# A change to a kernel

A Trainium2 kernel in raw Bass. Each change is traced through the code before it is run; then its result is given, and at the end why.

## The inputs

From the reference program:

~~~python
kernel_name = 'mk_adj_preln_d1_adj_r2_a94aad'
_drawn_inputs = setup_inputs
def setup_inputs(seed: int=0):
    np.random.seed(seed)
    _w = jnp.asarray
    def _rec_inputs():
        import jax
        import jax.numpy as jnp
        _gk = jax.random.key(seed)
        x = 7.22e-05 + 1 * jax.random.normal(jax.random.fold_in(_gk, 1), (8, 1024, 512), jnp.float32)
        _a = jax.random.bernoulli(jax.random.fold_in(_gk, 2), 0.015625, (8, 1024, 1024))
        _a = jnp.logical_or(_a, jnp.swapaxes(_a, -1, -2))
        _a = jnp.logical_or(_a, jnp.eye(1024, dtype=bool))
        _af = _a.astype(jnp.float32)
        _af = _af * jax.random.uniform(jax.random.fold_in(_gk, 3), (8, 1024, 1024), jnp.float32, 0.05, 4.42607)
        adj = _af
        return (x, adj)
    x, adj = _rec_inputs()
    def _L0_gnn_setup():
        import jax, jax.numpy as jnp
        import numpy as np
        NUM_HEADS = 16
        key = jax.random.key(seed)
        ks = jax.random.split(key, 7)
        B, N, D = (16, 256, 512)
        return {'x': jax.random.normal(ks[0], (B, N, D), dtype=jnp.float32), 'spatial_encoding': jax.random.normal(ks[1], (B, N, N), dtype=jnp.float32), 'edge_encoding': jax.random.normal(ks[2], (B, N, N), dtype=jnp.float32), 'Wq': jax.random.normal(ks[3], (D, D), dtype=jnp.float32) * D ** (-0.5), 'Wk': jax.random.normal(ks[4], (D, D), dtype=jnp.float32) * D ** (-0.5), 'Wv': jax.random.normal(ks[5], (D, D), dtype=jnp.float32) * D ** (-0.5), 'Wo': jax.random.normal(ks[6], (D, D), dtype=jnp.float32) * D ** (-0.5)}
    _L0_gnn_all = _L0_gnn_setup()
    _L0_gnn_in = {k: v for k, v in _L0_gnn_all.items() if k in ('Wq', 'Wk', 'Wv', 'Wo')}
    del _L0_gnn_all
    return {'x': x, 'adj': adj, 'L0_gnn_Wq': _L0_gnn_in['Wq'], 'L0_gnn_Wk': _L0_gnn_in['Wk'], 'L0_gnn_Wv': _L0_gnn_in['Wv'], 'L0_gnn_Wo': _L0_gnn_in['Wo']}
def setup_inputs(seed=0):
    import zlib
    import numpy as np
    out = dict(_drawn_inputs(seed))
    spreads = {}
    factors = {'L0_gnn_Wq': 3.331, 'L0_gnn_Wk': 3.282}
    for name, (base, spread) in spreads.items():
        noise = np.random.default_rng([zlib.crc32(name.encode()), seed]).standard_normal(out[name].shape)
        drawn = base * np.exp(spread * noise) if base else spread * noise
        out[name] = jnp.asarray(drawn.astype(out[name].dtype))
    for name, factor in factors.items():
        out[name] = (out[name] * factor).astype(out[name].dtype)
    return out
~~~

## The kernel

This version passes the check below.

~~~python
from contextlib import ExitStack
import numpy as np
import concourse.bass as bass
from concourse import mybir
ALU = mybir.AluOpType
ACT = mybir.ActivationFunctionType
AX = mybir.AxisListType
F32 = mybir.dt.float32
F32R = mybir.dt.float32r
I32 = mybir.dt.int32
P = 128
B, N, D, HEADS = 8, 1024, 512, 16
HD = D // HEADS
HPG = P // HD
G = HEADS // HPG
NT = N // P
MC = N // P
DC = D // P
HALF = N // 2
UPG = NT * HPG
U = G * UPG
PAIR = 2 * HPG
NP = U // PAIR
LEAF = 64
EPS = 1e-5
NEWTON = 3
RSQRT_BITS = float(0x5F3759DF)
QSCALE = float(D) ** -0.5 / 2.0
HI, LO = 0, 1
PRODUCTS = ((HI, HI), (HI, LO), (LO, HI))
PROJECT = ((2, "k", 0), (5, "k", 1), (18, "q", 0), (21, "q", 1),
           (23, "v", 0), (25, "vt", 0), (27, "v", 1), (29, "vt", 1))
SIDE = [(g * UPG + s, kind, g + 1, i) for g in range(G - 1) for s, kind, i in PROJECT]
LAST = (G - 1) * UPG
SIDE += [(LAST + 2 * t, "ln", G, t) for t in range(NT)]
SIDE += [(LAST + s, kind, G, i) for s, kind, i in (
    (15, "out", 0), (17, "k", 0), (18, "out", 1), (19, "k", 1), (21, "q", 0), (23, "q", 1),
    (25, "out", 2), (26, "out", 3), (30, "out", 4), (31, "out", 5))]
SIDE += [(U, kind, G, i) for kind, i in (
    ("v", 0), ("vt", 0), ("v", 1), ("vt", 1), ("out", 6), ("out", 7))]
SIDE += [(PAIR * (n + 1), "r", 0, n) for n in range(NP)]
SIDE.sort(key=lambda s: (s[0], s[1] != "r"))
FIRST = [(0, "ln", 0, t) for t in range(NT)] + [(0, kind, 0, i) for _, kind, i in PROJECT]
SPLIT = ("k", "q", "ln")
N_SIDE, N_FIRST = len(SIDE), len(FIRST)
N_SPLIT = sum(s[1] in SPLIT for s in SIDE)
N_FIRST_SPLIT = sum(s[1] in SPLIT for s in FIRST)
STACKS = 4 * HPG
def at_slot(slot):
    for n, (at, kind, g, i) in enumerate(SIDE):
        if at == slot:
            yield n, sum(t[1] in SPLIT for t in SIDE[:n]), kind, g, i
def first_pieces():
    for n, (_, kind, g, i) in enumerate(FIRST):
        yield n, sum(t[1] in SPLIT for t in FIRST[:n]), kind, g, i
def number(kind, g, i):
    return next(n for n, s in enumerate(SIDE) if s[1:] == (kind, g, i))
def unit(u):
    g, s = divmod(u, UPG)
    return g, s // HPG, s % HPG
WEIGHTS = ("k", "q", "v")
def weight_load(kind, g):
    return len(WEIGHTS) * g + WEIGHTS.index(kind)
def adj_attention_block(nc, x, adj, wq, wk, wv, wo, y):
    with ExitStack() as ctx:
        def sb(name, shape, dt=F32):
            return ctx.enter_context(nc.sbuf_tensor(name, shape, dt))
        def sem(name):
            return ctx.enter_context(nc.semaphore(name))
        w_split = nc.dram_tensor("w_split", [3, G, P, 2 * DC * P], F32, kind="Internal").ap()
        o_split = nc.dram_tensor("o_split", [2, G, P, N], F32, kind="Internal").ap()
        ident = sb("ident", [P, P])
        hT = [sb("hT_hi", [P, DC, N], F32R), sb("hT_lo", [P, DC, N], F32R)]
        w_proj = sb("w_proj", [P, 2, 2, DC, P], F32R)
        w_out = sb("w_out", [P, 2, DC, D], F32R)
        qf = sb("qf", [P, 2, HALF], F32R)
        kf = sb("kf", [P, 2, HALF], F32R)
        vTh = sb("vTh", [P, HALF])
        q_stack = sb("q_stack", [P, HPG, N], F32R)
        k_stack = sb("k_stack", [P, 2, HPG, N], F32R)
        v_sb = sb("v_sb", [P, 2, MC, P])
        adj_sb = sb("adj_sb", [P, 2, N])
        neg_a = sb("neg_a", [P, 2, N])
        prob = sb("prob", [P, 2, N])
        probT = sb("probT", [P, HPG, MC, 2 * P])
        x_ln = sb("x_ln", [P, 2, D])
        x_res = sb("x_res", [P, 2, D])
        o_norm = sb("o_norm", [P, 2 * P])
        recT = sb("recT", [P, 2 * P])
        o_hl = sb("o_hl", [P, 2, 2 * P], F32R)
        o_in = sb("o_in", [P, 2, 2, G, P], F32R)
        tree = sb("tree", [P, 512 + 256 + 128])
        leaf = sb("leaf", [P, 2, PAIR, LEAF])
        neg_max = sb("neg_max", [P, 2, PAIR])
        neg_sum = sb("neg_sum", [P, PAIR])
        nonzero = sb("nonzero", [P, PAIR])
        rec_sum = sb("rec_sum", [P, PAIR])
        rec = sb("rec", [P, PAIR])
        row_sum = sb("row_sum", [P, 2, PAIR])
        rec_rep = sb("rec_rep", [P, 2, HPG, HD])
        bn = sb("bn", [P, 6])
        mean_var = sb("mean_var", [P, 2])
        var_eps, rstd, newton = sb("var_eps", [P, 1]), sb("rstd", [P, 1]), sb("newton", [P, 1])
        ps = ctx.enter_context(nc.psum_tensor("ps", [P, 8, HALF], F32))
        side = ps[:, 7, :]
        heads_out = ps[:, 6, 0:2 * P]
        s_apart = sem("waits_carried_apart")
        s_zero, s_ident = sem("ident_zeroed"), sem("ident_ready")
        s_wload = [sem(f"weights_loaded_{i}") for i in range(4)]
        s_wt, s_whi, s_wlo = sem("weights_turned"), sem("weights_hi"), sem("weights_lo")
        s_wst = sem("weights_stored")
        s_adj = [sem("adj_loaded_0"), sem("adj_loaded_1")]
        s_x = [sem("x_ln_loaded_0"), sem("x_ln_loaded_1")]
        s_xr = [sem("x_res_loaded_0"), sem("x_res_loaded_1")]
        s_wp = [sem("w_proj_loaded_0"), sem("w_proj_loaded_1")]
        s_oin = [sem("o_in_loaded_0"), sem("o_in_loaded_1")]
        s_kst = sem("k_stacked")
        s_qst = [sem("q_stacked_0"), sem("q_stacked_1")]
        s_qk, s_max, s_exp = sem("scores_ready"), sem("max_ready"), sem("probs_ready")
        s_tree1, s_leaf = sem("scores_read_by_gpsimd"), sem("leaf_ready")
        s_tree = sem("tree_step")
        s_turn = sem("probs_turned")
        s_copy = [sem("first_half_copied"), sem("second_half_copied")]
        s_rr, s_rstep = sem("rec_rep_ready"), sem("rec_step")
        s_pv = sem("heads_ready")
        s_norm, s_ohi, s_olo = sem("o_norm_ready"), sem("o_hi_ready"), sem("o_lo_ready")
        s_ost = sem("o_stored")
        s_piece, s_hi, s_evac = sem("piece_ready"), sem("piece_hi"), sem("piece_evacuated")
        s_bn, s_mv, s_ve, s_guess = sem("bn_ready"), sem("mean_var_ready"), sem("var_eps_ready"), sem("rstd_guessed")
        s_newton, s_xn = sem("newton_step"), sem("xn_ready")
        s_y = [sem("y_stored_0"), sem("y_stored_1")]
        w_dram = (wk, wq, wv, wo)
        w_stage = [hT[0][:].rearrange("p c (h e) -> p (c h) e", h=2), hT[1][:].rearrange("p c (h e) -> p (c h) e", h=2),
                   k_stack[:, 0].rearrange("p c (h e) -> p (c h) e", h=2), w_out[:].rearrange("p s c e -> p (s c) e")]
        w_raw = probT[:].rearrange("p h c n -> p (h c n)").rearrange("p (w o d) -> p w o d", w=4, o=DC)
        block = ctx.enter_context(nc.Block())
        def pieces_before(b):
            return 0 if b is None else N_FIRST + b * N_SIDE
        def splits_before(b):
            return 0 if b is None else N_FIRST_SPLIT + b * N_SPLIT
        def groups_before(b):
            return 0 if b is None else b * G
        def norms_before(b):
            return 0 if b is None else NT + b * NT
        def apart(eng):
            eng.sem_inc(s_apart, 1)
        @block.sync
        def _(sp):
            def load_weights(load):
                g, which = divmod(load, len(WEIGHTS))
                sp.dma_start(w_proj[:, load % 2].rearrange("p s c e -> p (s c e)").bitcast(F32),
                             w_split[which, g % G]).then_inc(s_wp[load % 2], 16)
            def stack(kind, g, half):
                cols = slice(half * HALF, (half + 1) * HALF)
                for h in range(HPG):
                    dims = slice(h * HD, (h + 1) * HD)
                    for r in range(4):
                        rows = slice(r * HD, (r + 1) * HD)
                        if kind == "k":
                            sp.dma_start(k_stack[rows, g % 2, h, cols].bitcast(F32),
                                         kf[dims, r % 2, :].bitcast(F32)).then_inc(s_kst, 16)
                        else:
                            sp.dma_start(q_stack[rows, h, cols].bitcast(F32),
                                         qf[dims, r // 2, :].bitcast(F32)).then_inc(s_qst[half], 16)
            def load_x(b, t):
                sp.dma_start(x_ln[:, t % 2, :], x[b, t * P:(t + 1) * P, :]).then_inc(s_x[t % 2], 16)
            def load_adj(b, t):
                sp.dma_start(adj_sb[:, t % 2, :], adj[b, t * P:(t + 1) * P, :]).then_inc(s_adj[t % 2], 16)
            def store_heads(b, n):
                cols = slice((n % 4) * 2 * P, (n % 4 + 1) * 2 * P)
                sp.wait_ge(s_ohi, b * NP + n + 1)
                apart(sp)
                sp.wait_ge(s_olo, b * NP + n + 1)
                apart(sp)
                sp.dma_start(o_split[:, n // 4, :, cols].rearrange("s p n -> p s n"),
                             o_hl[:].bitcast(F32)).then_inc(s_ost, 16)
            def load_out_inputs(b, t):
                rows = slice(t * P, (t + 1) * P)
                if t >= 2:
                    sp.wait_ge(s_y[t % 2], 16 * (b * (NT // 2) + t // 2))
                    apart(sp)
                sp.dma_start(x_res[:, t % 2, :], x[b, rows, :]).then_inc(s_xr[t % 2], 16)
                sp.wait_ge(s_ost, 16 * (b * NP + (G - 1) * 4 + t // 2 + 1))
                apart(sp)
                for part in (HI, LO):
                    sp.dma_start(o_in[:, t % 2, part].bitcast(F32), o_split[part, :, :, rows].rearrange("g p n -> p g n")
                                 ).then_inc(s_oin[t % 2], 16)
            def after_piece(b, xb, n, kind, g, i):
                done = pieces_before(b) + n + 1
                if kind == "ln" and i + 2 < NT:
                    sp.wait_ge(s_piece, done)
                    apart(sp)
                    load_x(xb, i + 2)
                if kind == "k" or (kind == "q" and (i == 0 or b is None)):
                    if b is not None and kind == "q":
                        sp.wait_ge(s_qk, b * U + (g - 1) * UPG + UPG // 2)
                        apart(sp)
                    sp.wait_ge(s_evac, done)
                    apart(sp)
                    stack(kind, g, i)
                if kind in WEIGHTS and i == 1:
                    sp.wait_ge(s_piece, done)
                    apart(sp)
                    load_weights(weight_load(kind, g) + 2)
                if kind == "out":
                    sp.wait_ge(s_evac, done)
                    apart(sp)
                    sp.dma_start(y[b, i * P:(i + 1) * P, :], x_res[:, i % 2, :]).then_inc(s_y[i % 2], 16)
            for i, w in enumerate(w_dram):
                sp.dma_start(w_raw[:, i], w.rearrange("(o p) d -> p o d", p=P)).then_inc(s_wload[i], 16)
            load_x(0, 0)
            load_x(0, 1)
            load_adj(0, 0)
            for i in range(len(WEIGHTS)):
                sp.wait_ge(s_whi, DC * (i + 1))
                sp.wait_ge(s_wlo, DC * (i + 1))
                for g in range(G):
                    sp.dma_start(w_split[i, g].rearrange("p (s e) -> p s e", e=P),
                                 w_stage[i][:, :, g * P:(g + 1) * P].bitcast(F32)).then_inc(s_wst, 16)
            sp.wait_ge(s_wst, 16 * len(WEIGHTS) * G)
            load_weights(0)
            load_weights(1)
            for n, _, kind, g, i in first_pieces():
                after_piece(None, 0, n, kind, g, i)
            with sp.Fori(0, B) as b:
                nb = (b + 1) % B
                for u in range(U):
                    g, s = divmod(u, UPG)
                    if s % HPG == 0:
                        t = u // HPG + 1
                        if u:
                            sp.wait_ge(s_max, b * U + u)
                            apart(sp)
                        load_adj(b if t < NT * G else nb, t % NT)
                    if u > 0:
                        for n, _, kind, pg, i in at_slot(u - 1):
                            after_piece(b, nb, n, kind, pg, i)
                    if s == UPG - 1:
                        sp.wait_ge(s_qk, b * U + (g + 1) * UPG)
                        apart(sp)
                        sp.wait_ge(s_evac, pieces_before(b) + number("q", g + 1, 1) + 1)
                        apart(sp)
                        stack("q", g + 1, 1)
                    if u >= PAIR + 3 and (u - 3) % PAIR == 0:
                        store_heads(b, (u - 3) // PAIR - 1)
                    if u in (LAST - 4, LAST - 3):
                        load_x(nb, u - LAST + 4)
                    for t, at in ((0, 12), (1, 12), (2, 20), (3, 21), (4, 28), (5, 29)):
                        if u == LAST + at:
                            load_out_inputs(b, t)
                for n, _, kind, pg, i in at_slot(U - 1):
                    after_piece(b, nb, n, kind, pg, i)
                store_heads(b, NP - 1)
                load_out_inputs(b, NT - 2)
                load_out_inputs(b, NT - 1)
                for n, _, kind, pg, i in at_slot(U):
                    after_piece(b, nb, n, kind, pg, i)
                for i in range(2):
                    sp.wait_ge(s_y[i], 16 * (b * (NT // 2) + NT // 2))
                    apart(sp)
            for i in range(2):
                sp.wait_ge(s_y[i], 16 * B * NT // 2)
                apart(sp)
                sp.wait_ge(s_wp[i], 16 * (B * G * len(WEIGHTS) // 2 + (3 if i == 0 else 2)))
                apart(sp)
            sp.wait_ge(s_adj[0], 16 * (B * G * NT // 2 + 1))
            apart(sp)
        @block.gpsimd
        def _(pool):
            def rstd_of(k):
                pool.wait_ge(s_guess, k + 1)
                for step in range(NEWTON):
                    done = (k * NEWTON + step) * 4
                    pool.tensor_tensor(newton[:], rstd[:], rstd[:], ALU.mult).then_inc(s_newton, 1)
                    pool.wait_ge(s_newton, done + 1)
                    pool.tensor_tensor(newton[:], newton[:], var_eps[:], ALU.mult).then_inc(s_newton, 1)
                    pool.wait_ge(s_newton, done + 2)
                    apart(pool)
                    pool.tensor_scalar(newton[:], newton[:], -0.5, 1.5, ALU.mult, ALU.add).then_inc(s_newton, 1)
                    pool.wait_ge(s_newton, done + 3)
                    pool.tensor_tensor(rstd[:], rstd[:], newton[:], ALU.mult).then_inc(s_newton, 1)
                    if step + 1 < NEWTON:
                        pool.wait_ge(s_newton, done + 4)
            pool.memset(ident[:], 0.0).then_inc(s_zero, 1)
            pool.wait_ge(s_zero, 1)
            pool.affine_select(out=ident[:], in_=ident[:], compare_op=ALU.not_equal, fill=1.0, base=0,
                               pattern=[[-1, P]], channel_multiplier=1).then_inc(s_ident, 1)
            for t in range(NT):
                rstd_of(t)
            with pool.Fori(0, B) as b:
                for u in range(U):
                    n = u // PAIR
                    done = b * U + u
                    pool.wait_ge(s_max, done + 1)
                    pool.tensor_tensor(tree[:, 0:512], neg_a[:, u % 2, 0:512], neg_a[:, u % 2, 512:1024],
                                       ALU.add).then_inc(s_tree1, 1)
                    pool.wait_ge(s_tree1, done + 1)
                    pool.tensor_tensor(tree[:, 512:768], tree[:, 0:256], tree[:, 256:512],
                                       ALU.add).then_inc(s_tree, 1)
                    pool.wait_ge(s_tree, done * 2 + 1)
                    pool.tensor_tensor(tree[:, 768:896], tree[:, 512:640], tree[:, 640:768],
                                       ALU.add).then_inc(s_tree, 1)
                    pool.wait_ge(s_tree, done * 2 + 2)
                    pool.tensor_tensor(leaf[:, n % 2, u % PAIR, :], tree[:, 768:832], tree[:, 832:896],
                                       ALU.add).then_inc(s_leaf, 1)
                    if u >= LAST - 1 and (u - LAST) % 2 and (u - LAST + 1) // 2 < NT:
                        rstd_of(norms_before(b) + (u - LAST + 1) // 2)
        @block.tensor
        def _(pe):
            def scores(b, u):
                g, t, h = unit(u)
                if u >= 2:
                    pe.wait_ge(s_max, b * U + u - 1)
                if u % UPG == 0:
                    pe.wait_ge(s_kst, 16 * 2 * STACKS * (b * G + g + 1))
                    pe.wait_ge(s_qst[0], 16 * STACKS * (b * G + g + 1))
                if u % UPG == UPG // 2:
                    pe.wait_ge(s_qst[1], 16 * STACKS * (b * G + g + 1))
                for half in range(2):
                    mm = pe.matmul(ps[:, 2 * (u % 2) + half, :], q_stack[:, h, t * P:(t + 1) * P],
                                   k_stack[:, g % 2, h, half * HALF:(half + 1) * HALF], start=True, stop=True)
                mm.then_inc(s_qk, 1)
            def turn_probs(b, u):
                pe.wait_ge(s_exp, b * U + u + 1)
                for half in range(2):
                    if u:
                        pe.wait_ge(s_copy[half], b * U + u)
                    for c in range(4):
                        mm = pe.transpose(ps[:, 4 + half, c * P:(c + 1) * P],
                                          prob[:, u % 2, (4 * half + c) * P:(4 * half + c + 1) * P], ident[:])
                    mm.then_inc(s_turn, 1)
            def times_v(b, n):
                g = n // 4
                if n:
                    pe.wait_ge(s_norm, b * NP + n)
                pe.wait_ge(s_copy[0], b * U + PAIR * (n + 1))
                pe.wait_ge(s_copy[1], b * U + PAIR * (n + 1))
                pe.wait_ge(s_evac, pieces_before(b) + (number("vt", g, 1) + 1 if g else 0))
                for c in range(MC):
                    for h in range(HPG):
                        mm = pe.matmul(ps[h * HD:(h + 1) * HD, 6, 0:2 * P], v_sb[:, g % 2, c, h * HD:(h + 1) * HD],
                                       probT[:, h, c, :], start=(c == 0), stop=(c == MC - 1))
                mm.then_inc(s_pv, 1)
            def piece(b, n, kind, g, i):
                if n or b is not None:
                    pe.wait_ge(s_evac, pieces_before(b) + n)
                if kind in WEIGHTS:
                    load = weight_load(kind, g)
                    if i == 0:
                        loads = 0 if b is None else b * (G * len(WEIGHTS) // 2)
                        pe.wait_ge(s_wp[load % 2], 16 * (loads + load // 2 + 1))
                    for k, (c, (pw, ph)) in enumerate((c, p) for c in range(DC) for p in PRODUCTS):
                        mm = pe.matmul(side, w_proj[:, load % 2, pw, c, :], hT[ph][:, c, i * HALF:(i + 1) * HALF],
                                       start=(k == 0), stop=(k == DC * len(PRODUCTS) - 1))
                elif kind == "vt":
                    for c in range(4):
                        mm = pe.transpose(side[:, c * P:(c + 1) * P], vTh[:, c * P:(c + 1) * P], ident[:])
                elif kind == "ln":
                    pe.wait_ge(s_xn, norms_before(b) + i + 1)
                    for c in range(DC):
                        mm = pe.transpose(side[:, c * P:(c + 1) * P], x_ln[:, i % 2, c * P:(c + 1) * P], ident[:])
                elif kind == "r":
                    pe.wait_ge(s_rr, b * NP + i + 1)
                    for j in range(2):
                        mm = pe.transpose(side[:, j * P:(j + 1) * P],
                                          rec_rep[:, j].rearrange("p h d -> p (h d)"), ident[:])
                else:
                    pe.wait_ge(s_oin[i % 2], 32 * (b * (NT // 2) + i // 2 + 1))
                    for k, (c, (po, pw)) in enumerate((c, p) for c in range(G) for p in PRODUCTS):
                        mm = pe.matmul(side, o_in[:, i % 2, po, c, :], w_out[:, pw, c, :],
                                       start=(k == 0), stop=(k == G * len(PRODUCTS) - 1))
                mm.then_inc(s_piece, 1)
            pe.wait_ge(s_ident, 1)
            for k in range(4 * DC):
                w, ic = divmod(k, DC)
                if ic == 0:
                    pe.wait_ge(s_wload[w], 16)
                if k >= 4:
                    pe.wait_ge(s_wlo, k - 3)
                for oc in range(DC):
                    mm = pe.transpose(ps[:, k % 4, oc * P:(oc + 1) * P],
                                      w_raw[:, w, oc, ic * P:(ic + 1) * P], ident[:])
                mm.then_inc(s_wt, 1)
            pe.wait_ge(s_wlo, 4 * DC)
            for n, _, kind, g, i in first_pieces():
                piece(None, n, kind, g, i)
            with pe.Fori(0, B) as b:
                scores(b, 0)
                scores(b, 1)
                for u in range(U):
                    if u + 2 < U:
                        scores(b, u + 2)
                    turn_probs(b, u)
                    if u and u % PAIR == 0:
                        times_v(b, u // PAIR - 1)
                    for n, _, kind, g, i in at_slot(u):
                        piece(b, n, kind, g, i)
                times_v(b, NP - 1)
                for n, _, kind, g, i in at_slot(U):
                    piece(b, n, kind, g, i)
        @block.scalar
        def _(act):
            def probs(b, u):
                n = u // PAIR
                act.wait_ge(s_max, b * U + u + 1)
                if u >= 2:
                    act.wait_ge(s_turn, (b * U + u - 1) * 2)
                act.activation(prob[:, u % 2, :], neg_a[:, u % 2, :], ACT.Exp,
                               bias=neg_max[:, n % 2, u % PAIR:u % PAIR + 1], scale=-1.0,
                               accum_out=row_sum[:, n % 2, u % PAIR:u % PAIR + 1]).then_inc(s_exp, 1)
            def copy_turned(b, u):
                _, t, h = unit(u)
                act.wait_ge(s_turn, (b * U + u) * 2 + 1)
                if u >= PAIR:
                    act.wait_ge(s_pv, b * NP + u // PAIR)
                act.copy(probT[:, h, 0:4, (t % 2) * P:(t % 2 + 1) * P],
                         ps[:, 4, :].rearrange("p (c n) -> p c n", n=P)).then_inc(s_copy[0], 1)
            def split_hi(b, n, m, kind, g, i):
                if kind not in SPLIT:
                    return
                act.wait_ge(s_piece, pieces_before(b) + n + 1)
                if kind == "k":
                    if b is not None or i:
                        act.wait_ge(s_kst, 16 * STACKS * (groups_before(b) * 2 + 2 * g + i))
                    act.copy(kf[:, HI, :], side).then_inc(s_hi, 1)
                elif kind == "q":
                    if b is not None or i:
                        act.wait_ge(s_qst[1 - i], 16 * STACKS * (groups_before(b) + g + i))
                    act.mul(qf[:, HI, :], side, QSCALE).then_inc(s_hi, 1)
                else:
                    act.activation(hT[HI][:, :, i * P:(i + 1) * P], side.rearrange("p (c n) -> p c n", n=P),
                                   ACT.Relu).then_inc(s_hi, 1)
            def heads_hi(b, n):
                act.wait_ge(s_norm, b * NP + n + 1)
                if n:
                    act.wait_ge(s_ost, 16 * (b * NP + n))
                act.copy(o_hl[:, HI, :], o_norm[:]).then_inc(s_ohi, 1)
            for k in range(4 * DC):
                w, ic = divmod(k, DC)
                act.wait_ge(s_wt, k + 1)
                act.copy(w_stage[w][:, HI * DC + ic, :], ps[:, k % 4, :]).then_inc(s_whi, 1)
            act.wait_ge(s_wst, 16 * len(WEIGHTS) * G)
            for n, m, kind, g, i in first_pieces():
                split_hi(None, n, m, kind, g, i)
            with act.Fori(0, B) as b:
                probs(b, 0)
                for u in range(U):
                    if u + 1 < U:
                        probs(b, u + 1)
                    if u:
                        for n, m, kind, g, i in at_slot(u - 1):
                            split_hi(b, n, m, kind, g, i)
                    copy_turned(b, u)
                    if u > PAIR and u % PAIR == 1:
                        heads_hi(b, u // PAIR - 1)
                heads_hi(b, NP - 1)
                for n, m, kind, g, i in at_slot(U):
                    split_hi(b, n, m, kind, g, i)
        @block.vector
        def _(dve):
            def bias_and_max(b, u):
                _, t, _ = unit(u)
                n = u // PAIR
                tile = u // HPG
                dve.wait_ge(s_qk, b * U + u + 1)
                if u % HPG == 0:
                    dve.wait_ge(s_adj[tile % 2], 16 * (b * (G * NT // 2) + tile // 2 + 1))
                if u >= 2:
                    dve.wait_ge(s_exp, b * U + u - 1)
                    dve.wait_ge(s_tree1, b * U + u - 1)
                apart(dve)
                dve.tensor_tensor_reduce(
                    neg_a[:, u % 2, :], ps[:, 2 * (u % 2):2 * (u % 2) + 2, :].rearrange("p h m -> p (h m)"),
                    adj_sb[:, tile % 2, :], -2.0, 3.0e38, ALU.add, ALU.min,
                    neg_max[:, n % 2, u % PAIR:u % PAIR + 1]).then_inc(s_max, 1)
            def copy_turned(b, u):
                _, t, h = unit(u)
                dve.wait_ge(s_turn, (b * U + u) * 2 + 2)
                if u >= PAIR:
                    dve.wait_ge(s_pv, b * NP + u // PAIR)
                dve.tensor_copy(probT[:, h, 4:8, (t % 2) * P:(t % 2 + 1) * P],
                                ps[:, 5, :].rearrange("p (c n) -> p c n", n=P)).then_inc(s_copy[1], 1)
            def reciprocals(b, n):
                steps = (b * NP + n) * 5
                dve.wait_ge(s_leaf, b * U + PAIR * (n + 1))
                dve.wait_ge(s_exp, b * U + PAIR * (n + 1))
                dve.tensor_reduce(neg_sum[:], leaf[:, n % 2], AX.X, ALU.add).then_inc(s_rstep, 1)
                dve.reciprocal(rec_sum[:], row_sum[:, n % 2]).then_inc(s_rstep, 1)
                dve.tensor_scalar(nonzero[:], neg_max[:, n % 2], 0.0, None, ALU.not_equal).then_inc(s_rstep, 1)
                dve.wait_ge(s_rstep, steps + 3)
                dve.scalar_tensor_tensor(nonzero[:], neg_sum[:], 0.0, nonzero[:], ALU.not_equal, ALU.max
                                         ).then_inc(s_rstep, 1)
                dve.wait_ge(s_rstep, steps + 4)
                dve.tensor_tensor(rec[:], nonzero[:], rec_sum[:], ALU.mult).then_inc(s_rstep, 1)
                dve.wait_ge(s_rstep, steps + 5)
                dve.tensor_copy(rec_rep[:].rearrange("p j h d -> p (j h) d"),
                                rec[:].unsqueeze(2).to_broadcast([P, PAIR, HD])).then_inc(s_rr, 1)
            def tile_stats(b, t):
                k = norms_before(b) + t
                loads = (t // 2 + 1) if b is None else (b * (NT // 2) + NT // 2 + t // 2 + 1)
                dve.wait_ge(s_x[t % 2], 16 * loads)
                dve.bn_stats(bn[:], x_ln[:, t % 2, :]).then_inc(s_bn, 1)
                dve.wait_ge(s_bn, k + 1)
                apart(dve)
                dve.bn_aggr(mean_var[:], bn[:]).then_inc(s_mv, 1)
                dve.wait_ge(s_mv, k + 1)
                dve.tensor_scalar(var_eps[:], mean_var[:, 1:2], EPS, None, ALU.add).then_inc(s_ve, 1)
                dve.wait_ge(s_ve, k + 1)
                dve.tensor_scalar(rstd[:].bitcast(I32), var_eps[:].bitcast(I32), -0.5, RSQRT_BITS,
                                  ALU.mult, ALU.add).then_inc(s_guess, 1)
            def tile_norm(b, t):
                k = norms_before(b) + t
                dve.wait_ge(s_newton, (k + 1) * NEWTON * 4)
                dve.tensor_scalar(x_ln[:, t % 2, :], x_ln[:, t % 2, :], mean_var[:, 0:1], rstd[:, 0:1],
                                  ALU.subtract, ALU.mult).then_inc(s_xn, 1)
            def evacuate(b, n, m, kind, g, i):
                dve.wait_ge(s_piece, pieces_before(b) + n + 1)
                if kind in SPLIT:
                    dve.wait_ge(s_hi, splits_before(b) + m + 1)
                side_c = side.rearrange("p (c n) -> p c n", n=P)
                if kind == "k":
                    op = dve.scalar_tensor_tensor(kf[:, LO, :], side, 1.0, kf[:, HI, :].bitcast(F32),
                                                  ALU.mult, ALU.subtract)
                elif kind == "q":
                    op = dve.scalar_tensor_tensor(qf[:, LO, :], side, QSCALE, qf[:, HI, :].bitcast(F32),
                                                  ALU.mult, ALU.subtract)
                elif kind == "ln":
                    rows = slice(i * P, (i + 1) * P)
                    op = dve.scalar_tensor_tensor(hT[LO][:, :, rows], side_c, 0.0, hT[HI][:, :, rows].bitcast(F32),
                                                  ALU.max, ALU.subtract)
                elif kind == "v":
                    op = dve.tensor_copy(vTh[:], side)
                elif kind == "vt":
                    op = dve.tensor_copy(v_sb[:, g % 2, 4 * i:4 * i + 4, :], side_c)
                elif kind == "r":
                    op = dve.tensor_copy(recT[:], side[:, 0:2 * P])
                else:
                    dve.wait_ge(s_xr[i % 2], 16 * (b * (NT // 2) + i // 2 + 1))
                    op = dve.tensor_tensor(x_res[:, i % 2, :], side, x_res[:, i % 2, :], ALU.add)
                op.then_inc(s_evac, 1)
                if kind == "r":
                    dve.wait_ge(s_pv, b * NP + i + 1)
                    dve.wait_ge(s_evac, pieces_before(b) + n + 1)
                    dve.tensor_tensor(o_norm[:], heads_out, recT[:], ALU.mult).then_inc(s_norm, 1)
            def heads_lo(b, n):
                dve.wait_ge(s_ohi, b * NP + n + 1)
                dve.tensor_tensor(o_hl[:, LO, :], o_norm[:], o_hl[:, HI, :].bitcast(F32), ALU.subtract
                                  ).then_inc(s_olo, 1)
            for k in range(4 * DC):
                w, ic = divmod(k, DC)
                dve.wait_ge(s_whi, k + 1)
                dve.scalar_tensor_tensor(w_stage[w][:, LO * DC + ic, :], ps[:, k % 4, :], 1.0,
                                         w_stage[w][:, HI * DC + ic, :].bitcast(F32),
                                         ALU.mult, ALU.subtract).then_inc(s_wlo, 1)
            dve.wait_ge(s_wst, 16 * len(WEIGHTS) * G)
            for n, m, kind, g, i in first_pieces():
                if kind == "ln":
                    tile_stats(None, i)
                    tile_norm(None, i)
                evacuate(None, n, m, kind, g, i)
            with dve.Fori(0, B) as b:
                bias_and_max(b, 0)
                for u in range(U):
                    if u + 1 < U:
                        bias_and_max(b, u + 1)
                    if u % PAIR == 2 and u > PAIR:
                        heads_lo(b, u // PAIR - 1)
                    if u:
                        for n, m, kind, g, i in at_slot(u - 1):
                            evacuate(b, n, m, kind, g, i)
                    if u >= LAST and (u - LAST) % 2 == 0 and (u - LAST) // 2 < NT:
                        tile_norm(b, (u - LAST) // 2)
                    copy_turned(b, u)
                    if u and u % PAIR == 0:
                        reciprocals(b, u // PAIR - 1)
                    if u >= LAST - 1 and (u - LAST) % 2 and (u - LAST + 1) // 2 < NT:
                        tile_stats(b, (u - LAST + 1) // 2)
                reciprocals(b, NP - 1)
                for n, m, kind, g, i in at_slot(U - 1):
                    evacuate(b, n, m, kind, g, i)
                for n, m, kind, g, i in at_slot(U):
                    evacuate(b, n, m, kind, g, i)
                    if kind == "r":
                        heads_lo(b, NP - 1)
_INS = ["x", "adj", "L0_gnn_Wq", "L0_gnn_Wk", "L0_gnn_Wv", "L0_gnn_Wo"]
def kernel(**inputs):
    import concourse.bacc as bacc
    from concourse.bass_utils import run_bass_kernel_spmd
    nc = bacc.Bacc("TRN2", target_bir_lowering=False, num_devices=1)
    arrays, args = {}, []
    for name in _INS:
        a = np.ascontiguousarray(inputs[name])
        arrays[f"in_{name}"] = a
        args.append(nc.dram_tensor(f"in_{name}", a.shape, mybir.dt.from_np(a.dtype), kind="ExternalInput").ap())
    out = nc.dram_tensor("out_y", (B, N, D), F32, kind="ExternalOutput").ap()
    adj_attention_block(nc, *args, out)
    r = run_bass_kernel_spmd(nc, [arrays], core_ids=[0])
    return r.results[0]["out_y"]
~~~

## The check

Each version is built for the chip and then run in the instruction-level simulator with its race detector on. The run must end, and the outputs must be finite and agree with the reference within bounds. A version can fail by a data race, a semaphore race, a deadlock, NaN or inf, wrong values, a read of memory that it has not written, or a refusal by the build. The simulator fills memory that was never written with NaN and refuses most reads of bytes that still belong to an earlier tile.

## Change 1, to the kernel above

~~~diff
--- before.py
+++ after.py
@@ -28,18 +28,20 @@
 QSCALE = float(D) ** -0.5 / 2.0
 HI, LO = 0, 1
 PRODUCTS = ((HI, HI), (HI, LO), (LO, HI))
-PROJECT = ((2, "k", 0), (5, "k", 1), (18, "q", 0), (21, "q", 1),
+PROJECT = ((1, "k", 0), (6, "k", 1), (15, "q", 0), (20, "q", 1),
            (23, "v", 0), (25, "vt", 0), (27, "v", 1), (29, "vt", 1))
 SIDE = [(g * UPG + s, kind, g + 1, i) for g in range(G - 1) for s, kind, i in PROJECT]
 LAST = (G - 1) * UPG
-SIDE += [(LAST + 2 * t, "ln", G, t) for t in range(NT)]
+SIDE += [(LAST + 2 * t + 1, "ln", G, t) for t in range(NT)]
 SIDE += [(LAST + s, kind, G, i) for s, kind, i in (
-    (15, "out", 0), (17, "k", 0), (18, "out", 1), (19, "k", 1), (21, "q", 0), (23, "q", 1),
-    (25, "out", 2), (26, "out", 3), (30, "out", 4), (31, "out", 5))]
+    (17, "k", 0), (18, "out", 0), (19, "out", 1), (22, "k", 1), (25, "out", 2), (26, "q", 0),
+    (27, "out", 3), (30, "q", 1), (31, "out", 4))]
 SIDE += [(U, kind, G, i) for kind, i in (
-    ("v", 0), ("vt", 0), ("v", 1), ("vt", 1), ("out", 6), ("out", 7))]
+    ("v", 0), ("vt", 0), ("out", 5), ("v", 1), ("vt", 1), ("out", 6), ("out", 7))]
+LEAD = 2
 SIDE += [(PAIR * (n + 1), "r", 0, n) for n in range(NP)]
 SIDE.sort(key=lambda s: (s[0], s[1] != "r"))
+assert all(sum(s[0] == u for s in SIDE) <= 1 for u in range(U))
 FIRST = [(0, "ln", 0, t) for t in range(NT)] + [(0, kind, 0, i) for _, kind, i in PROJECT]
 SPLIT = ("k", "q", "ln")
 N_SIDE, N_FIRST = len(SIDE), len(FIRST)
@@ -245,7 +247,7 @@
                         store_heads(b, (u - 3) // PAIR - 1)
                     if u in (LAST - 4, LAST - 3):
                         load_x(nb, u - LAST + 4)
-                    for t, at in ((0, 12), (1, 12), (2, 20), (3, 21), (4, 28), (5, 29)):
+                    for t, at in ((0, 13), (1, 13), (2, 21), (3, 21), (4, 29), (5, 29)):
                         if u == LAST + at:
                             load_out_inputs(b, t)
                 for n, _, kind, pg, i in at_slot(U - 1):
@@ -303,8 +305,8 @@
                     pool.wait_ge(s_tree, done * 2 + 2)
                     pool.tensor_tensor(leaf[:, n % 2, u % PAIR, :], tree[:, 768:832], tree[:, 832:896],
                                        ALU.add).then_inc(s_leaf, 1)
-                    if u >= LAST - 1 and (u - LAST) % 2 and (u - LAST + 1) // 2 < NT:
-                        rstd_of(norms_before(b) + (u - LAST + 1) // 2)
+                    if u >= LAST and (u - LAST) % 2 == 0 and (u - LAST) // 2 < NT:
+                        rstd_of(norms_before(b) + (u - LAST) // 2)
         @block.tensor
         def _(pe):
             def scores(b, u):
@@ -384,12 +386,11 @@
             pe.wait_ge(s_wlo, 4 * DC)
             for n, _, kind, g, i in first_pieces():
                 piece(None, n, kind, g, i)
+            for u in range(LEAD):
+                scores(0, u)
             with pe.Fori(0, B) as b:
-                scores(b, 0)
-                scores(b, 1)
                 for u in range(U):
-                    if u + 2 < U:
-                        scores(b, u + 2)
+                    scores(b, u + LEAD)
                     turn_probs(b, u)
                     if u and u % PAIR == 0:
                         times_v(b, u // PAIR - 1)
@@ -442,11 +443,10 @@
             act.wait_ge(s_wst, 16 * len(WEIGHTS) * G)
             for n, m, kind, g, i in first_pieces():
                 split_hi(None, n, m, kind, g, i)
+            probs(0, 0)
             with act.Fori(0, B) as b:
-                probs(b, 0)
                 for u in range(U):
-                    if u + 1 < U:
-                        probs(b, u + 1)
+                    probs(b, u + 1)
                     if u:
                         for n, m, kind, g, i in at_slot(u - 1):
                             split_hi(b, n, m, kind, g, i)
@@ -558,23 +558,23 @@
                     tile_stats(None, i)
                     tile_norm(None, i)
                 evacuate(None, n, m, kind, g, i)
+            for u in range(LEAD):
+                bias_and_max(0, u)
             with dve.Fori(0, B) as b:
-                bias_and_max(b, 0)
                 for u in range(U):
-                    if u + 1 < U:
-                        bias_and_max(b, u + 1)
+                    bias_and_max(b, u + LEAD)
                     if u % PAIR == 2 and u > PAIR:
                         heads_lo(b, u // PAIR - 1)
                     if u:
                         for n, m, kind, g, i in at_slot(u - 1):
                             evacuate(b, n, m, kind, g, i)
-                    if u >= LAST and (u - LAST) % 2 == 0 and (u - LAST) // 2 < NT:
+                    if u > LAST and (u - LAST) % 2 and (u - LAST) // 2 < NT:
                         tile_norm(b, (u - LAST) // 2)
                     copy_turned(b, u)
                     if u and u % PAIR == 0:
                         reciprocals(b, u // PAIR - 1)
-                    if u >= LAST - 1 and (u - LAST) % 2 and (u - LAST + 1) // 2 < NT:
-                        tile_stats(b, (u - LAST + 1) // 2)
+                    if u >= LAST and (u - LAST) % 2 == 0 and (u - LAST) // 2 < NT:
+                        tile_stats(b, (u - LAST) // 2)
                 reciprocals(b, NP - 1)
                 for n, m, kind, g, i in at_slot(U - 1):
                     evacuate(b, n, m, kind, g, i)
~~~

### Trace

1. The diff, hunk by hunk.
   - `PROJECT`: k, q slots move from 2, 5, 18, 21 to 1, 6, 15, 20. Buffers kf, qf, k_stack, q_stack, w_proj; side bank 7.
   - `SIDE`: ln moves to `LAST + 2 * t + 1`. In the last group, out 0..4 sit at +18, +19, +25, +27, +31. `("out", 5)` moves from +31 to slot `U`, and k, q of group G go to +17, +22, +26, +30. `LEAD = 2` and an assert of one piece per slot are new.
   - SP: `load_out_inputs` slots become 13, 13, 21, 21, 29, 29. Touches x_res, o_in, s_xr, s_oin, s_y, s_ost.
   - Pool: `rstd_of` moves to trip `LAST + 2t`.
   - PE: scores of units 0, 1 go before the loop; the loop issues `scores(b, u + LEAD)`, up to unit 129. Banks 0-3, s_qk.
   - ACT: `probs(0, 0)` goes before the loop; the loop issues `probs(b, u + 1)` up to 128. prob, row_sum, s_exp.
   - DVE: `bias_and_max` runs two units ahead; `tile_norm` and `tile_stats` shift. neg_a, neg_max, s_max.

2. Constants: HPG = 4, G = 4, UPG = 32, U = 128, PAIR = 8, NP = 16, LAST = 96, NT = 8. "r" slots are 8, 16, ..., 128. PROJECT residues 1, 6, 15, 20, 23, 25, 27, 29 miss multiples of 8. The last group uses 97, 99, ..., 111, then 113, 114, 115, 118, 121, 122, 123, 126, 127, with r at 96, 104, 112, 120. No slot below 128 holds two, so the assert holds.

3. Does unit 128 at trip 126 address the next batch correctly? `unit(128)` gives g = 4, t = 0, h = 0, so `k_stack[:, 0]` and `s_kst` threshold b*G + 5, the same as group 0 of batch b + 1. Its k pieces are at 113 and 118 and q half 0 at 122, stacked on SP trips 114, 119, 123. Half 1 is awaited only at unit 16. `s_qst[0]` can therefore arrive before trip 126 needs it. The adjacency tile 32 is `load_adj(nb, 0)` at u = 124, after `s_max` reaches b*U + 124, which frees buffer 0. Closed, also for b = 7 where nb = 0.

4. Early k stacking: k of g + 1 at slot 32g + 1 rewrites `k_stack[:, (g+1)%2]`, last read by unit 32g - 1. PE has issued scores through 32g + 3 before that piece, and the Trainium skill's TensorE page says MATMULs complete in program order. The stack waits for `s_evac` of that piece. q half 0 at slot 15 waits for `s_qk` at g*32 + 16, and trip 15 has already issued unit 17. Closed.

5. Could the two-ahead DVE form a cycle? At trip u, `bias_and_max(b, u + 2)` waits for `s_qk` u + 3, issued by PE at trip u after the piece of slot u - 1. That piece waits for evacuation of earlier pieces, at latest slot u - 2, done on DVE trip u - 1. `s_exp` u + 1 comes from `probs(u)` on ACT trip u - 1, and `s_tree1` u + 1 from Pool trip u. At u = 9, r of slot 8 needs `s_rr` from DVE trip 8, already past. No cycle.

6. Are the guards `u >= 2` still enough? `probs(b, 1)` in a later batch skips `s_turn`, while prob[1] held unit 127. ACT has first passed `heads_hi(b, NP - 1)`, which waits for `s_norm`, behind `s_pv`, behind PE's turn of unit 127. Unit 128 itself waits for (b*U + 127)*2. For neg_max, unit 128 writes half 0, while the late `reciprocals(b, 15)` reads half 1. Closed.

7. ln chain: stats(t) at DVE trip 96 + 2t, rstd on Pool the same trip after its leaf, norm at 97 + 2t, PE piece at slot 97 + 2t. Pool tree work for unit 97 + 2t follows rstd, whose `s_guess` came from the previous DVE trip. stats(t + 1) overwrites mean_var only after norm(t). hT's last old reader is v at slot 91. Closed.

8. Output inputs inside the loop. `load_out_inputs` waits, for t >= 2, for `s_y[t % 2]` at 16 * (4b + t // 2). At u = 117, t = 2, 3 need stores of out 0 and 1, issued on SP trips 115 and 116. At u = 125, t = 4, 5 need stores of out 2 and 3, issued on trips 122 and 124. `s_ost` for n = 12, 13, 14 comes from SP trips 107, 115, 123. Closed for these.

9. The SP tail is unchanged: `at_slot(U - 1)`, then `store_heads(b, NP - 1)`, `load_out_inputs(b, NT - 2)`, `load_out_inputs(b, NT - 1)`, then `at_slot(U)`. Are the stores these need already issued?
   - t = 6 waits for `s_y[0]` at 16 * (4b + 3): out 0, 2, 4. out 4 is at slot 127 = U - 1, stored by the preceding `at_slot(U - 1)` loop. Satisfied.
   - t = 7 waits for `s_y[1]` at 16 * (4b + 3): out 1, 3, 5. For b = 0 the threshold is 48. Stores of out 1 and out 3 give 32. out 5 now sits in slot U, and its `sp.dma_start(y[b, ...], x_res[:, i % 2, :]).then_inc(s_y[i % 2], 16)` is issued by `after_piece` in the `at_slot(U)` loop, below this wait on the same queue.

10. Can anything else raise `s_y[1]`? Only that one `then_inc` line does, and only SP issues it. In the passing version out 5 was at LAST + 31 = slot 127, handled by `at_slot(U - 1)` before the wait, giving 48. Now SP waits for an increment that it would issue itself afterwards. PE and DVE can finish out 5 (its o_in was loaded at u = 125), but that raises s_evac, not s_y. PE then stalls at out 7 on `s_oin[1]`, which needs the load SP has not issued.

11. Remaining tail order: r, v 0, vt 0, out 5, v 1, vt 1, out 6, out 7. vTh is read by vt 0 before v 1 overwrites it, and `number` recomputes its indices. No earlier fault was found in batch 0: the new pre-loop scores wait for `s_kst` and `s_qst[0]`, and their banks were freed by `s_wlo` at 16.

12. Weighing: the stop at step 9 is certain on every schedule, at the end of the first batch. The cross-batch lookahead closes. The forecast is a hang: SP waits for `s_y[1]` >= 48 while it holds 32.

Verdict before the run: it deadlocks (chance of passing: 3 in 100).

### Result

The version deadlocked.

~~~text
DeadlockException: Deadlock detected!
simulate(): machine quiescent with 32 timeline(s) still parked — deadlock:
  core 0 I-1060: parked on SemWait { wait: SyncWait { sync_type: semaphore, id: 150, ant_name: Some("y_stored_1"), wait_mode: sem_ge_reg, wait_value: None, wait_reg: Some("SP_tmp_1044") }, receive_overhead_ns: 0 }
  core 0 I-12453: parked on SemWait { wait: SyncWait { sync_type: semaphore, id: 140, ant_name: Some("piece_ready"), wait_mode: sem_ge_reg, wait_value: None, wait_reg: Some("DVE_tmp_12450") }, receive_overhead_ns: 11 }
  core 0 I-1375: parked on SemWait { wait: SyncWait { sync_type: semaphore, id: 125, ant_name: Some("max_ready"), wait_mode: sem_ge_reg, wait_value: None, wait_reg: Some("Pool_tmp_1372") }, receive_overhead_ns: 35 }
  core 0 I-7592: parked on SemWait { wait: SyncWait { sync_type: semaphore, id: 120, ant_name: Some("o_in_loaded_1"), wait_mode: sem_ge_reg, wait_value: None, wait_reg: Some("PE_tmp_7573") }, receive_overhead_ns: 29 }
[cut]
~~~

## Trying a fix

Steps 9 and 10 found it: `I-1060`, parked on `y_stored_1`, fits SP waiting for the unissued `("out", 5)` store, and `I-7592`, on `o_in_loaded_1`, fits PE at out 7. The repair must issue that store before `load_out_inputs(b, NT - 1)`, leaving the schedule unchanged.

~~~diff
--- before.py
+++ after.py
@@ -255,7 +255,8 @@
                 store_heads(b, NP - 1)
                 load_out_inputs(b, NT - 2)
-                load_out_inputs(b, NT - 1)
                 for n, _, kind, pg, i in at_slot(U):
                     after_piece(b, nb, n, kind, pg, i)
+                    if kind == "out" and i == NT - 3:
+                        load_out_inputs(b, NT - 1)
                 for i in range(2):
                     sp.wait_ge(s_y[i], 16 * (b * (NT // 2) + NT // 2))
~~~

Out 5 uses inputs loaded at trip 125, so its store can issue and raise `s_y[1]` to 48 in batch 0. Only then are `x_res` and `o_in` half 1 refilled for out 7; `s_ost` needs no store beyond `store_heads(b, NP - 1)`. Counts per batch are unchanged. The remaining risk is a race hidden in later batches, where units 0 and 1 cross the boundary; the recounted waits close, so passing is likely. Chance of passing: 85 in 100.

The patched version passed the check.

The pass confirms that issuing out 5's store before the t = 7 wait ends the deadlock, and shows no second fault in the simulator; the patched version was not run on a chip. The patch cures the fault and keeps the change's schedule. In the patched order SP waits for out 5's store to finish before it handles v 1's weight load. The call could also follow v 1's `after_piece`, still ahead of out 7's.

## Why change 1 failed

The rule comes from the code: a wait can never be satisfied when an increment that its count needs is issued only after it on the same queue. Before the change, out 5 stood at slot `U - 1`, so SP's `at_slot(U - 1)` loop issued its store above the t = 7 call. A chip would hang too, as the Trainium skill's hang page names unsatisfiable semaphore waits as a cause (not run).

The trace in hindsight. The trace's forecast was right, and steps 9 and 10 decided it; both hold on recount. The parked semaphore is shared by several waits; together with the patched version, which moves only the t = 7 call, it settles which wait stops SP. The patched version's pass, with the two-ahead `scores` and `bias_and_max` and the one-ahead `probs` untouched by the patch, supports steps 3 to 7 in the simulator only. The trace named no second fault.

To carry over. When a piece moves to a later slot on a hand-scheduled queue, check every wait on the semaphore its store raises: where the waiting queue itself issues a store that the wait needs for its count, that store must stand above the wait, tail code after the loop included. A store that another queue issues must be able to go out while this queue waits.
